# A change to a kernel

A Trainium2 kernel in Tile for eight cores. Each change is traced through the code before it is run; then its result is given, and at the end why.

## The inputs

From the reference program:

~~~python
kernel_name = 'mk_prb_d1_jaxref_r4_a9d5df'
~~~

The reference program's inputs, by name, type and shape, before any split over the cores:

~~~text
L0_attn_x: bfloat16 [8, 512, 256]
L0_attn_ln1_g: bfloat16 [256]
L0_attn_ln1_b: bfloat16 [256]
L0_attn_ln2_g: bfloat16 [256]
L0_attn_ln2_b: bfloat16 [256]
L0_attn_att_time_mix: bfloat16 [1, 1, 256]
L0_attn_att_combined_mix: bfloat16 [1, 1, 256]
L0_attn_time_decay: bfloat16 [256]
L0_attn_time_first: bfloat16 [256]
L0_attn_Wk: bfloat16 [256, 256]
L0_attn_Wv: bfloat16 [256, 256]
L0_attn_Wr: bfloat16 [256, 256]
L0_attn_Wo: bfloat16 [256, 256]
L0_attn_ffn_time_mix: bfloat16 [1, 1, 256]
L0_attn_ffn_combined_mix: bfloat16 [1, 1, 256]
L0_attn_Fk: bfloat16 [1024, 256]
L0_attn_Fv: bfloat16 [256, 1024]
L0_attn_Fr: bfloat16 [256, 256]
L0_ffn_norm_weight: bfloat16 [256]
L0_ffn_router_weight: bfloat16 [16, 256]
L0_ffn_router_bias: bfloat16 [16]
L0_ffn_fc1_weight: bfloat16 [16, 1024, 256]
L0_ffn_fc1_bias: bfloat16 [16, 1024]
L0_ffn_fc2_weight: bfloat16 [16, 256, 1024]
L0_ffn_fc2_bias: bfloat16 [16, 256]
~~~

## The kernel

This version passes the check below. Parts that the changes do not touch are left out, as marked.

~~~python
import numpy as np
import concourse.bass as bass
from concourse import mybir
BF = mybir.dt.bfloat16
F32 = mybir.dt.float32
I32 = mybir.dt.int32
U32 = mybir.dt.uint32
A = mybir.AluOpType
AF = mybir.ActivationFunctionType
AX = mybir.AxisListType
RG = [list(range(8))]
EPS = 1e-5
ROUNDS = 6
MESH = ("core_a", "core_b", "hbm")
def input_shard_spec():
    return {
        "L0_attn_x": (MESH, None, None),
        "L0_ffn_fc1_weight": (MESH, None, None),
        "L0_ffn_fc1_bias": (MESH, None),
        "L0_ffn_fc2_weight": (MESH, None, None),
        "L0_ffn_fc2_bias": (MESH, None),
    }
def kernel(tc, ins, outs):
    nc = tc.nc
    out = outs[0]
    V, S_, G, T, SY = nc.vector, nc.scalar, nc.gpsimd, nc.tensor, nc.sync
    with tc.sbuf_pool(name="cst", bufs=1) as cp, tc.sbuf_pool(name="wk", bufs=1) as wp, \
            tc.sbuf_pool(name="rot", bufs=2) as rp, tc.psum_pool(name="ps", bufs=2) as pp:
        def ps_tp():
            return pp.tile([128, 1024], BF, name="tp")
        def ps_sm():
            return pp.tile([128, 512], F32, name="sm")
        def ps_tk():
            return pp.tile([128, 512], F32, name="tk")
        def ps_mm():
            return pp.tile([128, 512], F32, name="mm")
        ET = mybir.EngineType
        F16 = mybir.dt.float16
        x = wp.tile([128, 4, 256], BF, name="x")
        SY.dma_start(out=x[:], in_=ins["L0_attn_x"][0].rearrange("(i p) f -> p i f", p=128))
        rw = cp.tile([16, 256], BF, name="rw")
        SY.dma_start(out=rw[:], in_=ins["L0_ffn_router_weight"][:, :])
        nw16 = cp.tile([16, 256], BF, name="nw16")
        SY.dma_start(out=nw16[:], in_=ins["L0_ffn_norm_weight"][:].unsqueeze(0).broadcast_to([16, 256]))
        def load_w(name, nb, cols, src):
            t = wp.tile([128, nb, cols], BF, name=name)
            SY.dma_start(out=t[:], in_=src.rearrange("(b p) f -> p b f", p=128))
            return t
        wk_n = load_w("wk_n", 2, 256, ins["L0_attn_Wk"][:, :])
        wv_n = load_w("wv_n", 2, 256, ins["L0_attn_Wv"][:, :])
        wnat = wp.tile([128, 4, 2048], BF, name="wnat", tag="big16")
        f1_n = [wnat[:, e].rearrange("p (b f) -> p b f", b=8) for e in range(2)]
        f2_n = [wnat[:, 2 + e].rearrange("p (b f) -> p b f", b=2) for e in range(2)]
        def load_f2(e):
            SY.dma_start(out=f2_n[e], in_=ins["L0_ffn_fc2_weight"][e].rearrange("(b p) f -> p b f", p=128))
        load_f2(0)
# ... lines 57 to 59 left out
        NV = len(vnames)
        vrow = cp.tile([NV, 256], BF, name="vrow")
# ... lines 62 to 65 left out
        b1row = cp.tile([16, 128], BF, name="b1row")
# ... lines 67 to 71 left out
        rb = cp.tile([128, 16], BF, name="rb")
# ... lines 73 to 77 left out
        b2row = cp.tile([1, 2, 256], BF, name="b2row")
# ... lines 79 to 81 left out
        idf = cp.tile([128, 128], F32, name="idf")
        V.memset(idf[:], 1.0)
        G.affine_select(idf[:], idf[:], pattern=[[-1, 128]], compare_op=A.is_equal, fill=0.0, base=0, channel_multiplier=1)
        tiny = cp.tile([128, 1], F32, name="tiny")
        V.memset(tiny[:], 1e-37)
        warm = cp.tile([128, 1], F32, name="warm")
        S_.activation(warm[:], tiny[:], AF.Exp)
        mhalf = cp.tile([128, 4], F32, name="mhalf")
        V.memset(mhalf[:], -0.5)
        phalf = cp.tile([16, 1], F32, name="phalf")
        V.memset(phalf[:], 0.5)
        onesb = cp.tile([128, 128], BF, name="onesb")
        V.memset(onesb[:], 1.0)
        onesf = cp.tile([128, 128], F32, name="onesf")
        V.memset(onesf[:], 1.0)
        eb = cp.tile([128, 128], F16, name="eb")
# ... lines 98 to 100 left out
        pidx = cp.tile([128, 1], I32, name="pidx")
        G.iota(pidx[:], pattern=[[0, 1]], base=0, channel_multiplier=1)
        rsel = []
        for h in range(2):
            t = cp.tile([16, 2, 4, 16], F32, name=f"rsel{h}")
# ... lines 106 to 109 left out
        em = cp.tile([128, 2], F32, name="em")
        V.memset(em[:], 1.0)
        G.affine_select(em[:], em[:], pattern=[[-64, 2]], compare_op=A.is_equal, fill=0.0, base=0, channel_multiplier=1)
        tri = cp.tile([128, 128], BF, name="tri")
        G.affine_select(tri[:], onesb[:], pattern=[[1, 128]], compare_op=A.is_ge, fill=0.0, base=0, channel_multiplier=-1)
        isl = rp.tile([128, 64], I32, name="isl", bufs=1)
        G.iota(isl[:], pattern=[[1, 64]], base=1, channel_multiplier=0)
        d0 = cp.tile([128, 64], F32, name="d0")
        V.memset(d0[:], 1.0)
        V.memset(d0[:, 32:33], 0.0)
        idb = cp.tile([128, 128], BF, name="idb")
        V.tensor_copy(idb[:], idf[:])
        jint = cp.tile([128, 1], I32, name="jint")
        V.tensor_scalar(out=jint[:], in0=pidx[:], scalar1=15, scalar2=None, op0=A.bitwise_and)
        gint = cp.tile([128, 1], I32, name="gint")
        V.tensor_scalar(out=gint[:], in0=pidx[:], scalar1=63, scalar2=None, op0=A.bitwise_and)
        jcol = cp.tile([128, 1], F32, name="jcol")
        V.tensor_copy(jcol[:], jint[:])
        gcol = cp.tile([128, 1], F32, name="gcol")
        V.tensor_copy(gcol[:], gint[:])
        bm = cp.tile([128, 1], F32, name="bm")
        V.tensor_scalar(out=bm[:], in0=gcol[:], scalar1=15.5, scalar2=None, op0=A.is_le)
        jp = cp.tile([128, 1], F32, name="jp")
        V.tensor_scalar(out=jp[:], in0=jcol[:], scalar1=0.5, scalar2=None, op0=A.is_ge)
        V.tensor_tensor(out=bm[:], in0=bm[:], in1=jp[:], op=A.mult)
        jt = cp.tile([128, 128], F32, name="jt")
        V.tensor_scalar(out=jt[:], in0=onesf[:], scalar1=jcol[:], scalar2=None, op0=A.mult)
        X1 = wp.tile([128, 2, 514], F32, name="X1")
        Ai = wp.tile([128, 2, 513], F32, name="Ai")
        Bi = wp.tile([128, 2, 513], F32, name="Bi")
        X3 = wp.tile([128, 2, 514], BF, name="X3")
# ... lines 141 to 145 left out
        sl_io = cp.tile([128, 64, 16], BF, name="sl_io")
# ... lines 147 to 151 left out
        xT = wp.tile([128, 2, 512], BF, name="xT")
        S_.copy(xT[:].rearrange("p k t -> p (k t)"), xtp[:])
        st = wp.tile([128, 4, 6], F32, name="st")
        mv = wp.tile([128, 4, 2], F32, name="mv")
# ... lines 156 to 159 left out
        vv = wp.tile([128, 4], F32, name="vv")
        V.tensor_scalar(out=vv[:], in0=mv[:, :, 1], scalar1=1.0 + EPS, scalar2=EPS * EPS, op0=A.mult, op1=A.add)
        s = wp.tile([128, 4], F32, name="s")
        G.tensor_tensor(out=s[:], in0=vv[:], in1=mhalf[:], op=A.pow)
        wp16 = wp.tile([16, 256], F32, name="wp16")
        V.tensor_tensor(out=wp16[:], in0=rw[:], in1=nw16[:], op=A.mult)
# ... lines 166 to 170 left out
        whl = wp.tile([128, 2, 2, 16], BF, name="whl")
        wtv = wtp[:, 0:32].rearrange("p (k e) -> p k e", k=2)
        V.tensor_copy(whl[:, :, 0, :], wtv)
        V.tensor_tensor(out=whl[:, :, 1, :], in0=wtv, in1=whl[:, :, 0, :], op=A.subtract)
        sq = wp.tile([16, 256], F32, name="sq")
        ss = wp.tile([16, 1], F32, name="ss")
        S_.activation(sq[:], wp16[:], AF.Square, accum_out=ss[:])
        bnd = wp.tile([16, 1], F32, name="bnd")
        G.tensor_tensor(out=bnd[:], in0=ss[:], in1=phalf[:], op=A.pow)
        sj = cp.tile([128, 128], F16, name="sj")
        V.scalar_tensor_tensor(out=sj[:], in0=sjp[:, 0:128], scalar=jcol[:], in1=eb[:], op0=A.is_equal, op1=A.mult)
        sjh = cp.tile([128, 128], F16, name="sjh")
        V.tensor_scalar(out=sjh[:], in0=sj[:], scalar1=-0.5, scalar2=None, op0=A.mult)
# ... lines 184 to 191 left out
        L = wp.tile([128, 4, 16], F32, name="L")
        mW = wp.tile([128, 4, 16], F32, name="mW")
        def b4(ap):
            return ap.unsqueeze(2).broadcast_to([128, 4, 16])
        def b16(ap):
            return ap.unsqueeze(1).broadcast_to([128, 4, 16])
        V.tensor_tensor(out=mW[:], in0=b4(mv[:, :, 0]), in1=b16(swp[:, 0:16]), op=A.mult)
        V.tensor_tensor(out=L[:], in0=lgp[:, 0:64].rearrange("p (i e) -> p i e", i=4), in1=mW[:], op=A.subtract)
        V.tensor_tensor(out=L[:], in0=L[:], in1=b4(s[:]), op=A.mult)
        lt = wp.tile([16, 514], F32, name="lt")
        V.tensor_scalar(out=lt[:, 512:513], in0=bnd[:], scalar1=-16.16, scalar2=None, op0=A.mult)
        V.tensor_scalar(out=lt[:, 513:514], in0=bnd[:], scalar1=32.32 / 16.0, scalar2=None, op0=A.mult)
# ... lines 204 to 208 left out
        lr = wp.tile([16, 514], F32, name="lr")
        with tc.collective(replica_groups=RG, shared_outs=[lr[:]], sems=1) as cc:
            (rv,) = cc.sems
            inc = cc.remote_dma_broadcast_einops(lr[:], lt[:], remote_sem=rv, rearrange="R (S e) f -> S (R e) f")
            cc.wait_inc(rv, inc, acquire=[lr[:]])
        vc = cp.tile([128, 48], F32, name="vc")
        def vec(n, k):
            return vc[:, k * 16 + n:k * 16 + n + 1]
        def tr_unit(o, nat, c0, n, blocks, scale=None, eng="a"):
            tp = ps_tp()
            for q, (k, b) in enumerate(blocks[c0:c0 + n]):
                T.transpose(tp[:, q * 128:(q + 1) * 128], nat[:, b, k * 128:(k + 1) * 128], idb[:])
            of = o[:].rearrange("p k c -> p (k c)")[:, c0 * 128:(c0 + n) * 128]
            src = tp[:, 0:n * 128]
            if scale is None:
                (V.tensor_copy if eng == "v" else S_.copy)(of, src)
            elif eng == "v":
                V.tensor_scalar(out=of, in0=src, scalar1=scale, scalar2=None, op0=A.mult)
            else:
                S_.activation(of, src, AF.Copy, scale=scale)
        def tr_units(name, nat, nb, nk, scale=None, eng="aa"):
            o = wp.tile([128, nk, nb * 128], BF, name=name)
            blocks = [(k, b) for k in range(nk) for b in range(nb)]
            us = []
            for n_, c0 in enumerate(range(0, len(blocks), 8)):
                sc = scale(n_) if callable(scale) else scale
                us.append(lambda c0=c0, sc=sc, en=eng[n_ % 2]: tr_unit(o, nat, c0, min(8, len(blocks)), blocks, sc, en))
            return o, us
        wkT, u_wk = tr_units("wkT", wk_n, 2, 2)
        wvT, u_wv = tr_units("wvT", wv_n, 2, 2)
        wrT, u_wr = tr_units("wrT", wr_n, 2, 2)
        woT, u_wo = tr_units("woT", wo_n, 2, 2, scale=0.5)
        fkT, u_fk = tr_units("fkT", fk_n, 8, 2, eng="av")
        frT, u_fr = tr_units("frT", fr_n, 2, 2)
        fvT, u_fv = tr_units("fvT", fv_n, 2, 8, scale=0.5, eng="av")
        f1T, f2T, u_f1, u_f2 = [], [], [], []
        for e in range(2):
            o, u = tr_units(f"f1T{e}", f1_n[e], 8, 2, scale=lambda k: vec(10, k), eng="av")
            f1T.append(o)
            u_f1 += u
            o, u = tr_units(f"f2T{e}", f2_n[e], 2, 8, eng="av")
            f2T.append(o)
            u_f2 += u
        ns = wp.tile([128, 4], F32, name="ns")
        zf = wp.tile([128, 4, 256], F32, name="zf", tag="t4a")
        z = wp.tile([128, 4, 256], BF, name="z")
        zl = wp.tile([128, 4, 256], BF, name="zl")
        c1 = cp.tile([128, 2, 2], F32, name="c1")
        ed = cp.tile([128, 2], F32, name="ed")
        eu = cp.tile([128, 2], F32, name="eu")
        def u_z():
            V.scalar_tensor_tensor(out=ns[:], in0=mv[:, :, 0], scalar=-1.0, in1=s[:], op0=A.mult, op1=A.mult)
            for i in range(4):
                G.tensor_scalar(out=zf[:, i, :], in0=x[:, i, :], scalar1=s[:, i:i + 1], scalar2=ns[:, i:i + 1], op0=A.mult, op1=A.add)
            for i in range(4):
                V.tensor_scalar(out=z[:, i, :], in0=x[:, i, :], scalar1=s[:, i:i + 1], scalar2=ns[:, i:i + 1], op0=A.mult, op1=A.add)
            for i in range(4):
                G.tensor_tensor(out=zl[:, i, :], in0=zf[:, i, :], in1=z[:, i, :], op=A.subtract)
        def u_vec():
            vtp = ps_tp()
            for k in range(2):
                T.transpose(vtp[:, k * 16:k * 16 + NV], vrow[:, k * 128:(k + 1) * 128], idb[0:NV, 0:NV])
            T.transpose(vtp[:, 32:48], b1row[:], idb[0:16, 0:16])
            for k in range(2):
                V.tensor_copy(vc[:, k * 16:k * 16 + NV], vtp[:, k * 16:k * 16 + NV])
            V.tensor_copy(vc[:, 32:48], vtp[:, 32:48])
            for k in range(2):
                S_.activation(ed[:, k:k + 1], vec(4, k), AF.Exp)
                S_.activation(eu[:, k:k + 1], vec(5, k), AF.Exp)
            S_.activation(ed[:], ed[:], AF.Exp, scale=-1.0)
            for blk, (tmi, cmi) in enumerate([(2, 3), (8, 9)]):
                for k in range(2):
                    V.tensor_scalar(out=c1[:, blk, k:k + 1], in0=vec(tmi, k), scalar1=-1.0, scalar2=1.0, op0=A.mult, op1=A.add)
                V.tensor_tensor(out=c1[:, blk, 0:1], in0=c1[:, blk, 0:1], in1=vec(cmi, 0), op=A.add)
        X1b = wp.tile([128, 2, 512], BF, name="X1b")
        xmf = wp.tile([128, 2, 512], F32, name="xmf", tag="t4b")
        xm = wp.tile([128, 2, 512], BF, name="xm")
        xml = wp.tile([128, 2, 512], BF, name="xml")
        kk = wp.tile([128, 2, 512], F32, name="kk")
        kv = wp.tile([128, 2, 512], F32, name="kv")
        th = wp.tile([128, 2, 512], BF, name="th")
        ys = wp.tile([128, 2, 512], BF, name="ys")
        z2 = wp.tile([128, 4, 256], BF, name="z2")
        st2 = wp.tile([128, 4, 6], F32, name="st2")
        mv2 = wp.tile([128, 4, 2], F32, name="mv2")
        s2 = wp.tile([128, 4], F32, name="s2")
        ns2 = wp.tile([128, 4], F32, name="ns2")
        vv2 = wp.tile([128, 4], F32, name="vv2")
        xm2 = wp.tile([128, 2, 512], BF, name="xm2")
        k2 = wp.tile([128, 8, 512], BF, name="k2")
        th2 = wp.tile([128, 4, 256], BF, name="th2")
        sk = wp.tile([128, 4, 256], F32, name="sk")
        def mix_parts(xo, X, blk, tmi, cmi, dt):
            t0 = rp.tile([128, 512], dt, name=f"mixt{blk}")
            G.tensor_scalar(out=t0[:], in0=X[:, 0, 1:513], scalar1=vec(tmi, 0), scalar2=0.0, op0=A.mult, op1=A.add)
            t1 = rp.tile([128, 512], dt, name=f"mixt{blk}")
            G.tensor_scalar(out=t1[:], in0=X[:, 1, 1:513], scalar1=vec(tmi, 1), scalar2=0.0, op0=A.mult, op1=A.add)
            yield
            V.scalar_tensor_tensor(out=xo[:, 0, :], in0=X[:, 0, 0:512], scalar=c1[:, blk, 0:1], in1=t0[:], op0=A.mult, op1=A.add)
            yield
            u_ = rp.tile([128, 512], dt, name=f"mixu{blk}", bufs=1)
            V.scalar_tensor_tensor(out=u_[:], in0=X[:, 1, 0:512], scalar=c1[:, blk, 1:2], in1=t1[:], op0=A.mult, op1=A.add)
            yield
            V.scalar_tensor_tensor(out=xo[:, 1, :], in0=X[:, 1, 2:514], scalar=vec(cmi, 1), in1=u_[:], op0=A.mult, op1=A.add)
            yield
        def att1():
            for k in range(2):
                zp = ps_mm()
                for i in range(4):
                    for n, part in enumerate((z, zl)):
                        T.matmul(zp[:, i * 128:(i + 1) * 128], part[:, i, k * 128:(k + 1) * 128], idb[:], start=n == 0, stop=n == 1)
                S_.activation(X1[:, k, 1:513], zp[:], AF.Identity, scale=vec(0, k), bias=vec(1, k))
                V.tensor_scalar(out=X1b[:, k, :], in0=zp[:], scalar1=vec(0, k), scalar2=vec(1, k), op0=A.mult, op1=A.add)
                yield
            yield from mix_parts(xmf, X1, 0, 2, 3, F32)
            for k in range(2):
                V.tensor_copy(xm[:, k, :], xmf[:, k, :])
                G.tensor_tensor(out=xml[:, k, :], in0=xmf[:, k, :], in1=xm[:, k, :], op=A.subtract)
            yield
            for m in range(2):
                vp = ps_mm()
                for k in range(2):
                    T.matmul(vp[:], wvT[:, k, m * 128:(m + 1) * 128], xm[:, k, :], start=k == 0, stop=k == 1)
                kp = ps_mm()
                for n, (part, k) in enumerate([(xm, 0), (xm, 1), (xml, 0), (xml, 1)]):
                    T.matmul(kp[:], wkT[:, k, m * 128:(m + 1) * 128], part[:, k, :], start=n == 0, stop=n == 3)
                yield
                km = rp.tile([128, 512], F32, name="km", bufs=1)
                V.tensor_scalar(out=km[:], in0=kp[:], scalar1=60.0, scalar2=None, op0=A.min)
                S_.activation(kk[:, m, :], km[:], AF.Exp)
                yield
                V.tensor_tensor(out=kv[:, m, :], in0=vp[:], in1=kk[:, m, :], op=A.mult)
                yield
                V.tensor_tensor_scan(out=Bi[:, m, 1:513], data0=ed[:, m:m + 1].broadcast_to([128, 512]), data1=kk[:, m, :],
                                     initial=0.0, op0=A.mult, op1=A.add)
                yield
                den = rp.tile([128, 512], F32, name="den", bufs=1)
                V.scalar_tensor_tensor(out=den[:], in0=kk[:, m, :], scalar=eu[:, m:m + 1], in1=Bi[:, m, 0:512], op0=A.mult, op1=A.add)
                rec = rp.tile([128, 512], F32, name="rec")
                for c in range(4):
                    V.reciprocal(out=rec[:, c * 128:(c + 1) * 128], in_=den[:, c * 128:(c + 1) * 128])
                    yield
                V.tensor_tensor_scan(out=Ai[:, m, 1:513], data0=ed[:, m:m + 1].broadcast_to([128, 512]), data1=kv[:, m, :],
                                     initial=0.0, op0=A.mult, op1=A.add)
                yield
                num = rp.tile([128, 512], F32, name="num")
                V.scalar_tensor_tensor(out=num[:], in0=kv[:, m, :], scalar=eu[:, m:m + 1], in1=Ai[:, m, 0:512], op0=A.mult, op1=A.add)
                G.tensor_tensor(out=num[:], in0=num[:], in1=rec[:], op=A.mult)
                nums.append(num)
                yield
        nums = []
        def att2():
            for m in range(2):
                rpz = ps_mm()
                for k in range(2):
                    T.matmul(rpz[:], wrT[:, k, m * 128:(m + 1) * 128], xm[:, k, :], start=k == 0, stop=k == 1)
                S_.activation(th[:, m, :], rpz[:], AF.Tanh, scale=0.5)
                yield
                V.scalar_tensor_tensor(out=ys[:, m, :], in0=th[:, m, :], scalar=1.0, in1=nums[m][:], op0=A.add, op1=A.mult)
                yield
            ops = []
            for h in range(2):
                op = ps_mm()
                ops.append(op)
                for i2 in range(2):
                    i = 2 * h + i2
                    reg = op[:, i2 * 256:(i2 + 1) * 256]
                    for k in range(2):
                        T.matmul(reg, ys[:, k, i * 128:(i + 1) * 128], woT[:, k, :], start=k == 0, stop=False)
                    for k in range(2):
                        T.matmul(op[:, i2 * 256 + k * 128:i2 * 256 + (k + 1) * 128], X1b[:, k, i * 128:(i + 1) * 128], idb[:],
                                 start=False, stop=k == 1)
            for i in range(4):
                V.bn_stats(st2[:, i, :], ops[i // 2][:, (i % 2) * 256:(i % 2 + 1) * 256])
            yield
            for i in range(4):
                V.bn_aggr(mv2[:, i, :], st2[:, i, :])
            V.tensor_scalar(out=vv2[:], in0=mv2[:, :, 1], scalar1=EPS, scalar2=None, op0=A.add)
            G.tensor_tensor(out=s2[:], in0=vv2[:], in1=mhalf[:], op=A.pow)
            yield
            V.scalar_tensor_tensor(out=ns2[:], in0=mv2[:, :, 0], scalar=-1.0, in1=s2[:], op0=A.mult, op1=A.mult)
            for i in range(4):
                reg = ops[i // 2][:, (i % 2) * 256:(i % 2 + 1) * 256]
                if i % 2:
                    V.tensor_scalar(out=z2[:, i, :], in0=reg, scalar1=s2[:, i:i + 1], scalar2=ns2[:, i:i + 1], op0=A.mult, op1=A.add)
                else:
                    S_.activation(z2[:, i, :], reg, AF.Identity, scale=s2[:, i:i + 1], bias=ns2[:, i:i + 1])
            yield
            ztp2 = ps_tp()
            for i in range(4):
                for k in range(2):
                    T.transpose(ztp2[:, k * 512 + i * 128:k * 512 + (i + 1) * 128], z2[:, i, k * 128:(k + 1) * 128], idb[:])
            S_.activation(X3[:, 0, 1:513], ztp2[:, 0:512], AF.Identity, scale=vec(6, 0), bias=vec(7, 0))
            V.tensor_scalar(out=X3[:, 1, 1:513], in0=ztp2[:, 512:1024], scalar1=vec(6, 1), scalar2=vec(7, 1), op0=A.mult, op1=A.add)
            yield
            yield from mix_parts(xm2, X3, 1, 8, 9, BF)
        def att3():
            for f in range(8):
                fp = ps_mm()
                for k in range(2):
                    T.matmul(fp[:], fkT[:, k, f * 128:(f + 1) * 128], xm2[:, k, :], start=k == 0, stop=k == 1)
                yield
                rl = rp.tile([128, 512], BF, name="rl")
                V.tensor_scalar(out=rl[:], in0=fp[:], scalar1=0.0, scalar2=None, op0=A.max)
                G.tensor_tensor(out=k2[:, f, :], in0=rl[:], in1=rl[:], op=A.mult)
                yield
            for h in range(2):
                rp2 = ps_mm()
                for i2 in range(2):
                    i = 2 * h + i2
                    for k in range(2):
                        T.matmul(rp2[:, i2 * 256:(i2 + 1) * 256], xm2[:, k, i * 128:(i + 1) * 128], frT[:, k, :], start=k == 0, stop=k == 1)
                S_.activation(th2[:, 2 * h:2 * h + 2, :].rearrange("p a f -> p (a f)"), rp2[:], AF.Tanh, scale=0.5)
                yield
                vp2 = ps_mm()
                for i2 in range(2):
                    i = 2 * h + i2
                    for f in range(8):
                        T.matmul(vp2[:, i2 * 256:(i2 + 1) * 256], k2[:, f, i * 128:(i + 1) * 128], fvT[:, f, :], start=f == 0, stop=f == 7)
                yield
                V.scalar_tensor_tensor(out=sk[:, 2 * h:2 * h + 2, :].rearrange("p a f -> p (a f)"),
                                       in0=th2[:, 2 * h:2 * h + 2, :].rearrange("p a f -> p (a f)"), scalar=1.0,
                                       in1=vp2[:], op0=A.add, op1=A.mult)
                yield
        def run(g, n=10 ** 6):
            for _ in range(n):
                try:
                    next(g)
                except StopIteration:
                    return
        g1, g2, g3 = att1(), att2(), att3()
        u_z()
        u_wk[0]()
        u_wv[0]()
        u_vec()
        Lb = wp.tile([128, 4, 16], F32, name="Lb")
        mx = wp.tile([128, 4], F32, name="mx")
        pe = wp.tile([128, 4, 16], F32, name="pe")
        V.tensor_tensor(out=Lb[:], in0=L[:], in1=b16(rb[:]), op=A.add)
        V.tensor_reduce(out=mx[:], in_=Lb[:], axis=AX.X, op=A.max)
        V.tensor_tensor(out=Lb[:], in0=Lb[:], in1=b4(mx[:]), op=A.subtract)
        S_.activation(pe[:], Lb[:], AF.Exp)
        P0, P1 = ps_tk(), ps_tk()
        rs0 = rsel[0][:].rearrange("r a b c -> r (a b c)")
        rs1 = rsel[1][:].rearrange("r a b c -> r (a b c)")
        ini = ps_sm()
        T.matmul(ini[:, 0:2], rs0, lr[:, 512:514], start=True, stop=True)
        T.matmul(P0[:], rs0, lr[:, 0:512], start=True, stop=True)
        T.matmul(P1[:], rs1, lr[:, 0:512], start=True, stop=True)
        tkp = ps_sm()
        for i in range(4):
            T.transpose(tkp[:, i * 16:(i + 1) * 16], lr[:, i * 128:(i + 1) * 128], idf[0:16, 0:16])
        ltk = wp.tile([128, 2, 8, 4], F32, name="ltk")
        V.tensor_copy(ltk[:].rearrange("p e r i -> p i r e"), tkp[:, 0:64].rearrange("p (i r e) -> p i r e", i=4, r=8))
        step = wp.tile([128, ROUNDS], F32, name="step")
        J = wp.tile([128, ROUNDS], F32, name="J")
        lo = wp.tile([128, ROUNDS], F32, name="lo")
        lj = wp.tile([128, ROUNDS], F32, name="lj")
        thr = wp.tile([128, ROUNDS], F32, name="thr")
        V.tensor_copy(lo[:, 0:1], ini[:, 0:1])
        V.scalar_tensor_tensor(out=thr[:, 0:1], in0=jcol[:], scalar=ini[:, 1:2], in1=lo[:, 0:1], op0=A.mult, op1=A.add)
        for r in range(ROUNDS):
            V.tensor_scalar(out=step[:, r:r + 1], in0=ini[:, 1:2], scalar1=1.0 / 16 ** r, scalar2=None, op0=A.mult)
        V.tensor_scalar(out=J[:], in0=step[:], scalar1=jcol[:], scalar2=None, op0=A.mult)
        stE = wp.tile([128, 2], F32, name="stE")
        V.tensor_scalar(out=stE[:], in0=em[:], scalar1=step[:, ROUNDS - 1:ROUNDS], scalar2=None, op0=A.mult)
        cD = wp.tile([128, ROUNDS], F16, name="cD")
        cA = wp.tile([128, ROUNDS], F16, name="cA")
        bb = wp.tile([128, ROUNDS], F16, name="bb")
        loE = wp.tile([128, 2], F32, name="loE")
        re = wp.tile([128, 2], F32, name="re")
        def fill_round(r):
            run(g1, 1)
            [u_wr[0], u_f2[0], u_f2[1], u_f2[2], u_f2[3], u_f1[0]][r]()
        fills = [lambda r=r: fill_round(r) for r in range(ROUNDS)]
        run(g1, 1)
        for r in range(ROUNDS):
            jk = rp.tile([128, 512], BF, name="jk")
            jk2 = rp.tile([128, 512], BF, name="jk2")
            with nc.allow_low_precision(reason="integers up to 512"):
                V.tensor_scalar(out=jk[:], in0=P0[:], scalar1=thr[:, r:r + 1], scalar2=None, op0=A.is_ge, op1=A.add,
                                accum_out=cD[:, r:r + 1])
                S_.activation(jk2[:], P1[:], AF.Sign, bias=thr[:, r:r + 1], scale=-1.0, accum_out=cA[:, r:r + 1])
            cnt = ps_sm()
            T.matmul(cnt[:, 0:1], sj[:], cD[:, r:r + 1], start=True, stop=False)
            T.matmul(cnt[:, 0:1], sjh[:], cA[:, r:r + 1], start=False, stop=True)
            if r + 1 < ROUNDS:
                V.tensor_tensor(out=lj[:, r + 1:r + 2], in0=J[:, r + 1:r + 2], in1=lo[:, r:r + 1], op=A.add)
            else:
                V.tensor_scalar(out=loE[:], in0=em[:], scalar1=lo[:, r:r + 1], scalar2=None, op0=A.mult)
            V.scalar_tensor_tensor(out=bb[:, r:r + 1], in0=cnt[:, 0:1], scalar=-768.0, in1=bm[:], op0=A.is_ge, op1=A.mult)
            npz = ps_sm()
            T.matmul(npz[:, 0:1], eb[:], bb[:, r:r + 1], start=True, stop=True)
            fills[r]()
            if r + 1 < ROUNDS:
                V.scalar_tensor_tensor(out=thr[:, r + 1:r + 2], in0=npz[:, 0:1], scalar=step[:, r:r + 1], in1=lj[:, r + 1:r + 2],
                                       op0=A.mult, op1=A.add)
                V.scalar_tensor_tensor(out=lo[:, r + 1:r + 2], in0=npz[:, 0:1], scalar=step[:, r:r + 1], in1=lo[:, r:r + 1],
# ... lines 507 to 511 left out
        mask = wp.tile([128, 64], BF, name="mask")
        V.tensor_tensor(out=mask[:].rearrange("p (e c) -> p e c", e=2), in0=ltk[:].rearrange("p e r i -> p e (r i)"),
                        in1=t2p[:, 0:2].unsqueeze(2).broadcast_to([128, 2, 32]), op=A.is_ge)
# ... lines 515 to 517 left out
        inc_t = wp.tile([128, 64], F32, name="inc_t")
        V.tensor_tensor_scan(out=inc_t[:], data0=d0[:], data1=wpp[:, 64:128], initial=0.0, op0=A.mult, op1=A.add)
        exc = wp.tile([128, 2, 8, 4], F32, name="exc")
        exf = exc[:].rearrange("p e r i -> p (e r i)")
        V.tensor_tensor(out=exf, in0=inc_t[:], in1=wpp[:, 64:128], op=A.subtract)
        pos = wp.tile([128, 64], F32, name="pos")
        V.tensor_tensor(out=pos[:], in0=exf, in1=wpp[:, 0:64], op=A.add)
        sel = wp.tile([128, 64], F32, name="sel")
        V.scalar_tensor_tensor(out=sel[:], in0=pos[:], scalar=256.0, in1=mask[:], op0=A.is_le, op1=A.mult)
        loc = wp.tile([128, 64], F32, name="loc")
        V.tensor_tensor(out=loc[:].rearrange("p (a i) -> p a i", i=4), in0=pos[:].rearrange("p (a i) -> p a i", i=4),
                        in1=exc[:].rearrange("p e r i -> p (e r) i")[:, :, 0:1].broadcast_to([128, 16, 4]), op=A.subtract)
        cms = wp.tile([128, 8, 4, 2], BF, name="cms")
        V.tensor_tensor(out=cms[:].rearrange("p r i e -> p e r i"), in0=loc[:].rearrange("p (e r i) -> p e r i", e=2, r=8),
                        in1=sel[:].rearrange("p (e r i) -> p e r i", e=2, r=8), op=A.mult)
        cmr = wp.tile([128, 8, 4, 2], BF, name="cmr")
        with tc.collective(replica_groups=RG, shared_outs=[cmr[:]], sems=1) as cc:
            (rv,) = cc.sems
            inc = cc.remote_dma_broadcast_einops(cmr[:], cms[:], remote_sem=rv, rearrange="R p S i e -> S p R i e")
            cc.wait_inc(rv, inc, acquire=[cmr[:]])
        run(g1, 3)
        u_f1[1]()
        u_f1[2]()
        cm = wp.tile([128, 4, 16], BF, name="cm")
        V.tensor_copy(cm[:].rearrange("p i (r e) -> p r i e", e=2), cmr[:])
        SM = wp.tile([128, 4, 64, 16], BF, name="SM")
        dp = [[ps_tk() for _ in range(2)], [ps_sm() for _ in range(2)]]
        for i in range(4):
            V.tensor_tensor(out=SM[:, i], in0=sl_io[:], in1=cm[:, i, :].unsqueeze(1).broadcast_to([128, 64, 16]), op=A.is_equal)
            for k in range(2):
                for h in range(2):
                    T.matmul(dp[k][h][:], z[:, i, k * 128:(k + 1) * 128],
                             SM[:, i, h * 32:(h + 1) * 32, :].rearrange("p l c -> p (l c)"), start=i == 0, stop=i == 3)
        xs_ = wp.tile([128, 8, 2, 2, 64], BF, name="xs_")
        for k in range(2):
            for h in range(2):
                o_ = xs_[:, :, k, :, h * 32:(h + 1) * 32]
                i_ = dp[k][h][:].rearrange("p (l r e) -> p r e l", r=8, e=2)
                if h == 0:
                    S_.copy(o_, i_)
                else:
                    V.tensor_copy(o_, i_)
        xr = wp.tile([128, 8, 2, 2, 64], BF, name="xr")
        with tc.collective(replica_groups=RG, shared_outs=[xr[:]], sems=1) as cc:
            (rv,) = cc.sems
            inc = cc.remote_dma_broadcast_einops(xr[:].rearrange("p r k e l -> p r (k e l)"), xs_[:].rearrange("p r k e l -> p r (k e l)"),
                                                 remote_sem=rv, rearrange="R p S f -> S p R f")
            cc.wait_inc(rv, inc, acquire=[xr[:]])
        run(g1)
        u_f1[3]()
        u_wo[0]()
        u_fk[0]()
        u_fk[1]()
        u_fr[0]()
        u_fv[0]()
        u_fv[1]()
        gp = wp.tile([128, 4, 16], F32, name="gp")
        msk = wp.tile([128, 4, 16], F32, name="msk")
        V.tensor_scalar(out=msk[:], in0=cm[:], scalar1=0.0, scalar2=None, op0=A.is_gt)
        V.tensor_tensor(out=gp[:], in0=pe[:], in1=msk[:], op=A.mult)
        gs = wp.tile([128, 4], F32, name="gs")
        V.tensor_reduce(out=gs[:], in_=gp[:], axis=AX.X, op=A.add)
        V.tensor_scalar(out=gs[:], in0=gs[:], scalar1=1e-37, scalar2=None, op0=A.max)
        V.reciprocal(out=gs[:], in_=gs[:])
        gb = wp.tile([128, 4, 16], BF, name="gb")
        V.tensor_tensor(out=gb[:], in0=gp[:], in1=b4(gs[:]), op=A.mult)
        ST = wp.tile([128, 4, 8, 128], BF, name="ST")
        def u_st(i):
            (G if i % 2 else V).tensor_tensor(out=SM[:, i], in0=SM[:, i], in1=gb[:, i, :].unsqueeze(1).broadcast_to([128, 64, 16]), op=A.mult)
            sv = SM[:, i].rearrange("p l (r e) -> p e l r", e=2)
            stp = ps_tp()
            for n in range(8):
                T.transpose(stp[:, n * 128:(n + 1) * 128], sv[:, n // 4, (n % 4) * 16:(n % 4 + 1) * 16, :], idb[:])
            V.tensor_copy(ST[:, i].rearrange("p n t -> p (n t)"), stp[:])
        ysend = wp.tile([128, 4, 2, 256], BF, name="ysend", tag="t4a")
        def fc2(e, m2):
            yp = ps_sm()
            for mi_ in range(2):
                mt = 2 * m2 + mi_
                reg = yp[:, mi_ * 256:(mi_ + 1) * 256]
                T.matmul(reg, onesb[0:1, :], b2row[:, e, :], start=True, stop=False)
                for f in range(8):
                    T.matmul(reg, hall[:, e, f, mt * 128:(mt + 1) * 128], f2T[e][:, f, :], start=False, stop=f == 7)
            V.tensor_copy(ysend[:, m2 * 2:m2 * 2 + 2, e, :], yp[:].rearrange("p (m f) -> p m f", m=2))
        hall = wp.tile([128, 2, 8, 512], BF, name="hall", tag="big16")
        for e in range(2):
            h_ = hall[:, e]
            for f in range(8):
                hp = ps_tk()
                for k in range(2):
                    T.matmul(hp[:], f1T[e][:, k, f * 128:(f + 1) * 128], xr[:, :, k, e, :], start=k == 0, stop=k == 1)
                S_.activation(h_[:, f, :].rearrange("p (l r) -> p r l", r=8), hp[:].rearrange("p (r l) -> p r l", r=8), AF.Gelu, bias=vc[:, 32 + e * 8 + f:33 + e * 8 + f])
                if e == 0:
                    run(g2, 2)
                else:
                    if f in (2, 5):
                        fc2(0, f // 3)
                    run(g3, 1)
        fc2(1, 0)
        fc2(1, 1)
        yr = wp.tile([128, 4, 2, 256], BF, name="yr", tag="t4b")
        with tc.collective(replica_groups=RG, shared_outs=[yr[:]], sems=1) as cc:
            (rv,) = cc.sems
            inc = cc.remote_dma_broadcast_einops(yr[:], ysend[:], remote_sem=rv, rearrange="R (l S) m e f -> S (l R) m e f")
            cc.wait_inc(rv, inc, acquire=[yr[:]])
        run(g2)
        run(g3)
        for i in range(4):
            u_st(i)
        fin = wp.tile([128, 4, 256], BF, name="fin")
        for h in range(2):
            ap_ = ps_mm()
            for i2 in range(2):
                i = 2 * h + i2
# ... lines 632 to 641 left out
        fa = wp.tile([128, 8, 4, 256], BF, name="fa", tag="big16")
# ... lines 643 to 650 left out
~~~

## The check

Each version is built for the chip and then run in the instruction-level simulator with its race detector on. The run must end, and the outputs must be finite and agree with the reference within bounds. A version can fail by a data race, a semaphore race, a deadlock, NaN or inf, wrong values, a read of memory that it has not written, or a refusal by the build. The simulator fills memory that was never written with NaN and refuses most reads of bytes that still belong to an earlier tile. Tile gives a tile its slot at its first write; tiles of one tag take their slots in the order in which the code first writes them, while other ready work may be reordered; a deadlock over slots is found when the kernel is built.

## Change 1, to the kernel above

~~~diff
--- before.py
+++ after.py
@@ -84,6 +84,8 @@
         G.affine_select(idf[:], idf[:], pattern=[[-1, 128]], compare_op=A.is_equal, fill=0.0, base=0, channel_multiplier=1)
         tiny = cp.tile([128, 1], F32, name="tiny")
         V.memset(tiny[:], 1e-37)
+        c60 = cp.tile([128, 1], F32, name="c60")
+        V.memset(c60[:], 60.0)
         warm = cp.tile([128, 1], F32, name="warm")
         S_.activation(warm[:], tiny[:], AF.Exp)
         mhalf = cp.tile([128, 4], F32, name="mhalf")
@@ -243,10 +245,10 @@
         fvT, u_fv = tr_units("fvT", fv_n, 2, 8, scale=0.5, eng="av")
         f1T, f2T, u_f1, u_f2 = [], [], [], []
         for e in range(2):
-            o, u = tr_units(f"f1T{e}", f1_n[e], 8, 2, scale=lambda k: vec(10, k), eng="av")
+            o, u = tr_units(f"f1T{e}", f1_n[e], 8, 2, scale=lambda k: vec(10, k), eng="aa")
             f1T.append(o)
             u_f1 += u
-            o, u = tr_units(f"f2T{e}", f2_n[e], 2, 8, eng="av")
+            o, u = tr_units(f"f2T{e}", f2_n[e], 2, 8, eng="aa")
             f2T.append(o)
             u_f2 += u
         ns = wp.tile([128, 4], F32, name="ns")
@@ -259,11 +261,10 @@
         def u_z():
             V.scalar_tensor_tensor(out=ns[:], in0=mv[:, :, 0], scalar=-1.0, in1=s[:], op0=A.mult, op1=A.mult)
             for i in range(4):
-                G.tensor_scalar(out=zf[:, i, :], in0=x[:, i, :], scalar1=s[:, i:i + 1], scalar2=ns[:, i:i + 1], op0=A.mult, op1=A.add)
-            for i in range(4):
-                V.tensor_scalar(out=z[:, i, :], in0=x[:, i, :], scalar1=s[:, i:i + 1], scalar2=ns[:, i:i + 1], op0=A.mult, op1=A.add)
-            for i in range(4):
-                G.tensor_tensor(out=zl[:, i, :], in0=zf[:, i, :], in1=z[:, i, :], op=A.subtract)
+                S_.activation(zf[:, i, :], x[:, i, :], AF.Identity, scale=s[:, i:i + 1], bias=ns[:, i:i + 1])
+            for i in range(4):
+                V.tensor_copy(z[:, i, :], zf[:, i, :])
+                V.tensor_tensor(out=zl[:, i, :], in0=zf[:, i, :], in1=z[:, i, :], op=A.subtract)
         def u_vec():
             vtp = ps_tp()
             for k in range(2):
@@ -311,61 +312,64 @@
             yield
             V.scalar_tensor_tensor(out=xo[:, 1, :], in0=X[:, 1, 2:514], scalar=vec(cmi, 1), in1=u_[:], op0=A.mult, op1=A.add)
             yield
-        def att1():
-            for k in range(2):
-                zp = ps_mm()
-                for i in range(4):
-                    for n, part in enumerate((z, zl)):
-                        T.matmul(zp[:, i * 128:(i + 1) * 128], part[:, i, k * 128:(k + 1) * 128], idb[:], start=n == 0, stop=n == 1)
-                S_.activation(X1[:, k, 1:513], zp[:], AF.Identity, scale=vec(0, k), bias=vec(1, k))
-                V.tensor_scalar(out=X1b[:, k, :], in0=zp[:], scalar1=vec(0, k), scalar2=vec(1, k), op0=A.mult, op1=A.add)
-                yield
-            yield from mix_parts(xmf, X1, 0, 2, 3, F32)
+        def x1(k):
+            zp = ps_mm()
+            for i in range(4):
+                for n, part in enumerate((z, zl)):
+                    T.matmul(zp[:, i * 128:(i + 1) * 128], part[:, i, k * 128:(k + 1) * 128], idb[:], start=n == 0, stop=n == 1)
+            S_.activation(X1[:, k, 1:513], zp[:], AF.Identity, scale=vec(0, k), bias=vec(1, k))
+        def xmcopy():
             for k in range(2):
                 V.tensor_copy(xm[:, k, :], xmf[:, k, :])
                 G.tensor_tensor(out=xml[:, k, :], in0=xmf[:, k, :], in1=xm[:, k, :], op=A.subtract)
-            yield
+                G.tensor_copy(X1b[:, k, :], X1[:, k, 1:513])
+        vps, recs = {}, {}
+        def vr_mm(m):
+            rpz = ps_mm()
+            for k in range(2):
+                T.matmul(rpz[:], wrT[:, k, m * 128:(m + 1) * 128], xm[:, k, :], start=k == 0, stop=k == 1)
+            S_.activation(th[:, m, :], rpz[:], AF.Tanh, scale=0.5)
+            vps[m] = ps_mm()
+            for k in range(2):
+                T.matmul(vps[m][:], wvT[:, k, m * 128:(m + 1) * 128], xm[:, k, :], start=k == 0, stop=k == 1)
+        def k_mm(m):
+            kp = ps_mm()
+            for n, (part, k) in enumerate([(xm, 0), (xm, 1), (xml, 0), (xml, 1)]):
+                T.matmul(kp[:], wkT[:, k, m * 128:(m + 1) * 128], part[:, k, :], start=n == 0, stop=n == 3)
+            km = rp.tile([128, 512], F32, name="km", bufs=1)
+            S_.activation(km[:], kp[:], AF.Relu, scale=-1.0, bias=c60[:])
+            S_.activation(kk[:, m, :], km[:], AF.Exp, scale=-1.0, bias=c60[:])
+        def wkv(m):
+            V.tensor_tensor(out=kv[:, m, :], in0=vps[m][:], in1=kk[:, m, :], op=A.mult)
+            G.tensor_scalar(out=th[:, m, :], in0=th[:, m, :], scalar1=1.0, scalar2=1.0, op0=A.mult, op1=A.add)
+            yield
+            V.tensor_tensor_scan(out=Bi[:, m, 1:513], data0=ed[:, m:m + 1].broadcast_to([128, 512]), data1=kk[:, m, :],
+                                 initial=0.0, op0=A.mult, op1=A.add)
+            yield
+            den = rp.tile([128, 512], F32, name="den", bufs=1)
+            V.scalar_tensor_tensor(out=den[:], in0=kk[:, m, :], scalar=eu[:, m:m + 1], in1=Bi[:, m, 0:512], op0=A.mult, op1=A.add)
+            yield
+            V.tensor_tensor_scan(out=Ai[:, m, 1:513], data0=ed[:, m:m + 1].broadcast_to([128, 512]), data1=kv[:, m, :],
+                                 initial=0.0, op0=A.mult, op1=A.add)
+            num = rp.tile([128, 512], F32, name="num")
+            G.tensor_scalar(out=num[:], in0=kv[:, m, :], scalar1=eu[:, m:m + 1], scalar2=0.0, op0=A.mult, op1=A.add)
+            G.tensor_tensor(out=num[:], in0=num[:], in1=Ai[:, m, 0:512], op=A.add)
+            G.tensor_tensor(out=num[:], in0=num[:], in1=th[:, m, :], op=A.mult)
+            yield
+            rec = rp.tile([128, 512], F32, name="rec")
+            for c in range(4):
+                V.reciprocal(out=rec[:, c * 128:(c + 1) * 128], in_=den[:, c * 128:(c + 1) * 128])
+                if c < 3:
+                    yield
+            V.tensor_tensor(out=ys[:, m, :], in0=num[:], in1=rec[:], op=A.mult)
+            yield
+        def att1():
             for m in range(2):
-                vp = ps_mm()
-                for k in range(2):
-                    T.matmul(vp[:], wvT[:, k, m * 128:(m + 1) * 128], xm[:, k, :], start=k == 0, stop=k == 1)
-                kp = ps_mm()
-                for n, (part, k) in enumerate([(xm, 0), (xm, 1), (xml, 0), (xml, 1)]):
-                    T.matmul(kp[:], wkT[:, k, m * 128:(m + 1) * 128], part[:, k, :], start=n == 0, stop=n == 3)
-                yield
-                km = rp.tile([128, 512], F32, name="km", bufs=1)
-                V.tensor_scalar(out=km[:], in0=kp[:], scalar1=60.0, scalar2=None, op0=A.min)
-                S_.activation(kk[:, m, :], km[:], AF.Exp)
-                yield
-                V.tensor_tensor(out=kv[:, m, :], in0=vp[:], in1=kk[:, m, :], op=A.mult)
-                yield
-                V.tensor_tensor_scan(out=Bi[:, m, 1:513], data0=ed[:, m:m + 1].broadcast_to([128, 512]), data1=kk[:, m, :],
-                                     initial=0.0, op0=A.mult, op1=A.add)
-                yield
-                den = rp.tile([128, 512], F32, name="den", bufs=1)
-                V.scalar_tensor_tensor(out=den[:], in0=kk[:, m, :], scalar=eu[:, m:m + 1], in1=Bi[:, m, 0:512], op0=A.mult, op1=A.add)
-                rec = rp.tile([128, 512], F32, name="rec")
-                for c in range(4):
-                    V.reciprocal(out=rec[:, c * 128:(c + 1) * 128], in_=den[:, c * 128:(c + 1) * 128])
-                    yield
-                V.tensor_tensor_scan(out=Ai[:, m, 1:513], data0=ed[:, m:m + 1].broadcast_to([128, 512]), data1=kv[:, m, :],
-                                     initial=0.0, op0=A.mult, op1=A.add)
-                yield
-                num = rp.tile([128, 512], F32, name="num")
-                V.scalar_tensor_tensor(out=num[:], in0=kv[:, m, :], scalar=eu[:, m:m + 1], in1=Ai[:, m, 0:512], op0=A.mult, op1=A.add)
-                G.tensor_tensor(out=num[:], in0=num[:], in1=rec[:], op=A.mult)
-                nums.append(num)
-                yield
-        nums = []
+                if m:
+                    vr_mm(1)
+                    k_mm(1)
+                yield from wkv(m)
         def att2():
-            for m in range(2):
-                rpz = ps_mm()
-                for k in range(2):
-                    T.matmul(rpz[:], wrT[:, k, m * 128:(m + 1) * 128], xm[:, k, :], start=k == 0, stop=k == 1)
-                S_.activation(th[:, m, :], rpz[:], AF.Tanh, scale=0.5)
-                yield
-                V.scalar_tensor_tensor(out=ys[:, m, :], in0=th[:, m, :], scalar=1.0, in1=nums[m][:], op0=A.add, op1=A.mult)
-                yield
             ops = []
             for h in range(2):
                 op = ps_mm()
@@ -409,7 +413,10 @@
                     T.matmul(fp[:], fkT[:, k, f * 128:(f + 1) * 128], xm2[:, k, :], start=k == 0, stop=k == 1)
                 yield
                 rl = rp.tile([128, 512], BF, name="rl")
-                V.tensor_scalar(out=rl[:], in0=fp[:], scalar1=0.0, scalar2=None, op0=A.max)
+                if f % 4 == 3:
+                    V.tensor_scalar(out=rl[:], in0=fp[:], scalar1=0.0, scalar2=None, op0=A.max)
+                else:
+                    S_.activation(rl[:], fp[:], AF.Relu)
                 G.tensor_tensor(out=k2[:, f, :], in0=rl[:], in1=rl[:], op=A.mult)
                 yield
             for h in range(2):
@@ -437,17 +444,20 @@
                 except StopIteration:
                     return
         g1, g2, g3 = att1(), att2(), att3()
+        u_wk[0]()
         u_z()
-        u_wk[0]()
+        u_vec()
+        u_f2[0]()
         u_wv[0]()
-        u_vec()
+        x1(0)
         Lb = wp.tile([128, 4, 16], F32, name="Lb")
         mx = wp.tile([128, 4], F32, name="mx")
         pe = wp.tile([128, 4, 16], F32, name="pe")
-        V.tensor_tensor(out=Lb[:], in0=L[:], in1=b16(rb[:]), op=A.add)
-        V.tensor_reduce(out=mx[:], in_=Lb[:], axis=AX.X, op=A.max)
-        V.tensor_tensor(out=Lb[:], in0=Lb[:], in1=b4(mx[:]), op=A.subtract)
-        S_.activation(pe[:], Lb[:], AF.Exp)
+        def u_pe():
+            V.tensor_tensor(out=Lb[:], in0=L[:], in1=b16(rb[:]), op=A.add)
+            V.tensor_reduce(out=mx[:], in_=Lb[:], axis=AX.X, op=A.max)
+            V.tensor_tensor(out=Lb[:], in0=Lb[:], in1=b4(mx[:]), op=A.subtract)
+            S_.activation(pe[:], Lb[:], AF.Exp)
         P0, P1 = ps_tk(), ps_tk()
         rs0 = rsel[0][:].rearrange("r a b c -> r (a b c)")
         rs1 = rsel[1][:].rearrange("r a b c -> r (a b c)")
@@ -455,11 +465,6 @@
         T.matmul(ini[:, 0:2], rs0, lr[:, 512:514], start=True, stop=True)
         T.matmul(P0[:], rs0, lr[:, 0:512], start=True, stop=True)
         T.matmul(P1[:], rs1, lr[:, 0:512], start=True, stop=True)
-        tkp = ps_sm()
-        for i in range(4):
-            T.transpose(tkp[:, i * 16:(i + 1) * 16], lr[:, i * 128:(i + 1) * 128], idf[0:16, 0:16])
-        ltk = wp.tile([128, 2, 8, 4], F32, name="ltk")
-        V.tensor_copy(ltk[:].rearrange("p e r i -> p i r e"), tkp[:, 0:64].rearrange("p (i r e) -> p i r e", i=4, r=8))
         step = wp.tile([128, ROUNDS], F32, name="step")
         J = wp.tile([128, ROUNDS], F32, name="J")
         lo = wp.tile([128, ROUNDS], F32, name="lo")
@@ -467,21 +472,33 @@
         thr = wp.tile([128, ROUNDS], F32, name="thr")
         V.tensor_copy(lo[:, 0:1], ini[:, 0:1])
         V.scalar_tensor_tensor(out=thr[:, 0:1], in0=jcol[:], scalar=ini[:, 1:2], in1=lo[:, 0:1], op0=A.mult, op1=A.add)
-        for r in range(ROUNDS):
-            V.tensor_scalar(out=step[:, r:r + 1], in0=ini[:, 1:2], scalar1=1.0 / 16 ** r, scalar2=None, op0=A.mult)
-        V.tensor_scalar(out=J[:], in0=step[:], scalar1=jcol[:], scalar2=None, op0=A.mult)
         stE = wp.tile([128, 2], F32, name="stE")
-        V.tensor_scalar(out=stE[:], in0=em[:], scalar1=step[:, ROUNDS - 1:ROUNDS], scalar2=None, op0=A.mult)
         cD = wp.tile([128, ROUNDS], F16, name="cD")
         cA = wp.tile([128, ROUNDS], F16, name="cA")
         bb = wp.tile([128, ROUNDS], F16, name="bb")
         loE = wp.tile([128, 2], F32, name="loE")
         re = wp.tile([128, 2], F32, name="re")
-        def fill_round(r):
-            run(g1, 1)
-            [u_wr[0], u_f2[0], u_f2[1], u_f2[2], u_f2[3], u_f1[0]][r]()
-        fills = [lambda r=r: fill_round(r) for r in range(ROUNDS)]
-        run(g1, 1)
+        ltk = wp.tile([128, 2, 8, 4], F32, name="ltk")
+        gx = mix_parts(xmf, X1, 0, 2, 3, F32)
+        def p0():
+            x1(1)
+            u_f2[1]()
+            run(gx, 1)
+        def u_tk():
+            tkp = ps_sm()
+            for i in range(4):
+                T.transpose(tkp[:, i * 16:(i + 1) * 16], lr[:, i * 128:(i + 1) * 128], idf[0:16, 0:16])
+            V.tensor_copy(ltk[:].rearrange("p e r i -> p i r e"), tkp[:, 0:64].rearrange("p (i r e) -> p i r e", i=4, r=8))
+        def p1():
+            u_tk()
+            u_wr[0]()
+            u_f2[2]()
+        def p4():
+            vr_mm(0)
+            u_pe()
+        nop = lambda: None
+        dfill = [nop, nop, lambda: run(gx, 1), lambda: run(gx, 1), lambda: run(gx, 1), xmcopy]
+        fills = [p0, p1, u_f2[3], u_f1[0], u_f1[1], p4]
         for r in range(ROUNDS):
             jk = rp.tile([128, 512], BF, name="jk")
             jk2 = rp.tile([128, 512], BF, name="jk2")
@@ -489,6 +506,12 @@
                 V.tensor_scalar(out=jk[:], in0=P0[:], scalar1=thr[:, r:r + 1], scalar2=None, op0=A.is_ge, op1=A.add,
                                 accum_out=cD[:, r:r + 1])
                 S_.activation(jk2[:], P1[:], AF.Sign, bias=thr[:, r:r + 1], scale=-1.0, accum_out=cA[:, r:r + 1])
+            if r == 0:
+                for q in range(ROUNDS):
+                    V.tensor_scalar(out=step[:, q:q + 1], in0=ini[:, 1:2], scalar1=1.0 / 16 ** q, scalar2=None, op0=A.mult)
+                V.tensor_scalar(out=J[:], in0=step[:], scalar1=jcol[:], scalar2=None, op0=A.mult)
+                V.tensor_scalar(out=stE[:], in0=em[:], scalar1=step[:, ROUNDS - 1:ROUNDS], scalar2=None, op0=A.mult)
+            dfill[r]()
             cnt = ps_sm()
             T.matmul(cnt[:, 0:1], sj[:], cD[:, r:r + 1], start=True, stop=False)
             T.matmul(cnt[:, 0:1], sjh[:], cA[:, r:r + 1], start=False, stop=True)
@@ -535,9 +558,10 @@
             (rv,) = cc.sems
             inc = cc.remote_dma_broadcast_einops(cmr[:], cms[:], remote_sem=rv, rearrange="R p S i e -> S p R i e")
             cc.wait_inc(rv, inc, acquire=[cmr[:]])
-        run(g1, 3)
-        u_f1[1]()
+        k_mm(0)
         u_f1[2]()
+        u_f1[3]()
+        run(g1, 1)
         cm = wp.tile([128, 4, 16], BF, name="cm")
         V.tensor_copy(cm[:].rearrange("p i (r e) -> p r i e", e=2), cmr[:])
         SM = wp.tile([128, 4, 64, 16], BF, name="SM")
@@ -548,6 +572,7 @@
                 for h in range(2):
                     T.matmul(dp[k][h][:], z[:, i, k * 128:(k + 1) * 128],
                              SM[:, i, h * 32:(h + 1) * 32, :].rearrange("p l c -> p (l c)"), start=i == 0, stop=i == 3)
+        run(g1, 1)
         xs_ = wp.tile([128, 8, 2, 2, 64], BF, name="xs_")
         for k in range(2):
             for h in range(2):
@@ -563,14 +588,10 @@
             inc = cc.remote_dma_broadcast_einops(xr[:].rearrange("p r k e l -> p r (k e l)"), xs_[:].rearrange("p r k e l -> p r (k e l)"),
                                                  remote_sem=rv, rearrange="R p S f -> S p R f")
             cc.wait_inc(rv, inc, acquire=[xr[:]])
-        run(g1)
-        u_f1[3]()
         u_wo[0]()
+        run(g1, 3)
         u_fk[0]()
         u_fk[1]()
-        u_fr[0]()
-        u_fv[0]()
-        u_fv[1]()
         gp = wp.tile([128, 4, 16], F32, name="gp")
         msk = wp.tile([128, 4, 16], F32, name="msk")
         V.tensor_scalar(out=msk[:], in0=cm[:], scalar1=0.0, scalar2=None, op0=A.is_gt)
@@ -608,12 +629,17 @@
                     T.matmul(hp[:], f1T[e][:, k, f * 128:(f + 1) * 128], xr[:, :, k, e, :], start=k == 0, stop=k == 1)
                 S_.activation(h_[:, f, :].rearrange("p (l r) -> p r l", r=8), hp[:].rearrange("p (r l) -> p r l", r=8), AF.Gelu, bias=vc[:, 32 + e * 8 + f:33 + e * 8 + f])
                 if e == 0:
-                    run(g2, 2)
+                    run(g1, 1)
+                    if f in (2, 3, 4):
+                        [u_fr[0], u_fv[0], u_fv[1]][f - 2]()
                 else:
                     if f in (2, 5):
                         fc2(0, f // 3)
-                    run(g3, 1)
+                    run(g1, 1)
+        run(g1)
+        run(g2, 1)
         fc2(1, 0)
+        run(g2, 3)
         fc2(1, 1)
         yr = wp.tile([128, 4, 2, 256], BF, name="yr", tag="t4b")
         with tc.collective(replica_groups=RG, shared_outs=[yr[:]], sems=1) as cc:
~~~

### Trace

1. The hunks, in the diff's order.
 - `c60`: a new [128,1] F32 tile in `cst`.
 - `f1T`/`f2T` copies: both engines letters become "a" (ScalarE).
 - `u_z`: `zf` on ScalarE, `z` copied from `zf`, `zl` on VectorE.
 - `att1`: split into `x1`, `xmcopy`, `vr_mm`, `k_mm`, `wkv`. Touches mm PSUM tiles, `X1b`, `km`, `th`, `num`, `rec`, `ys`.
 - `att2`: loses its `th`/`ys` loop.
 - `att3`: ReLU on ScalarE for six of eight f.
 - Prologue: reordered, `u_pe` deferred.
 - Search rounds: `tkp`, `step`, `J`, `stE` moved; `dfill` and `fills` rewritten.
 - After the collectives: g1, f1, fr and fv units moved.
 - Expert loop: `g1` replaces `g2` and `g3`; `g2` runs around `fc2(1, ·)`.

2. `c60` and the clamp. `V.memset(c60[:], 60.0)` precedes every use as a [128,1] bias on ScalarE. `km` = relu(60 − kp), then exp(60 − km) = exp(min(kp, 60)). That equals the old clamp. Forming 60 − kp in fp32 adds an absolute error of a few 1e-6, so about that relative error in `kk`. No fault.

3. Unit counts. `f1T{e}` has 2·8 = 16 blocks, giving two units per e, and `u_f1` has four. `f2T{e}` likewise, so `u_f2` has four. Calls: `u_f2[0]` in the prologue, [1] in `p0`, [2] in `p1`, [3] in `fills[2]`; `u_f1[0]`, [1] in `fills[3]`, `fills[4]`; [2], [3] after the second collective. Each is called exactly once. The scaled ones need `vc`, written by `u_vec()` earlier. All reads of `wnat` come before `hall`, which shares tag `big16`, is first written. The loads of `f1_n` and the remaining `f2_n` lie in omitted lines that the change does not touch.

4. `u_z`. `S_.activation(zf..., AF.Identity, scale=s, bias=ns)` uses pointer operands, which the Trainium skill's ScalarE page allows. `ns` is written in the line before. `z` is `zf` rounded, and `zl` is the remainder, so z + zl still represents `zf`. Closed.

5. Is `X1` whole before the mix reads it? `x1(0)` runs after `u_vec()` and `u_z()`. `p0` calls `x1(1)` and then `run(gx, 1)`, which writes t0 from X[:,0] and t1 from X[:,1]. The three `dfill` calls at r = 2, 3, 4 emit `xo[:, 0, :]`, `u_`, `xo[:, 1, :]`. At r = 5 `xmcopy` reads both halves of `xmf`. Four yields, four calls; closed. The border columns of `X1` depend on omitted lines, with the read ranges unchanged.

6. `xmcopy` puts `X1b` on GpSimd from `X1[:, k, 1:513]`: both operands are in SBUF, so PSUM is not touched. All new `G` operations in `wkv` use `th`, `kv`, `num`, `Ai`, `eu`, also SBUF. Legal.

7. Slots of sm in the rounds. `ini` first, then cnt0. At r = 0 the `step` lines read `ini` before `cnt = ps_sm()`; npz0 therefore takes `ini`'s slot after its last reader. At r = 1: cnt1, npz1, then `p1` writes `tkp`, while npz1 is not yet read. Does `tkp` block? With two slots it takes cnt1's, whose last reader is the `bb` line above. Then `thr` reads npz1, cnt2 takes `tkp`'s slot, already read by the `ltk` copy, and npz2 takes npz1's. No cycle. Rounds 2 to 5 alternate as before.

8. Values in the rounds: `step` and `J` are written within r = 0 before `lj[:, 1:2]` reads J and `thr[:, 1:2]` reads step. `thr[:, 0:1]` uses `ini` directly. `stE` is written at r = 0, and `ltk` at r = 1, before `mask`. Closed.

9. Slots of mm. `x1(0)`, `x1(1)`: one tile each, read at once. At r = 5 `vr_mm(0)` writes rpz and `vps[0]`; `wrT` was built in `p1`, `wvT` in the prologue. `vps[0]` stays live until `wkv(0)`. `k_mm(0)` after the collective writes kp, taking rpz's slot, which the Tanh has read. `run(g1, 1)` then reads `vps[0]`. Any mm use in the omitted lines between would matter; the printed neighbours there use sm and tk, and nothing printed shows an mm tile. Not followed further.

10. Trips of `g1`. `wkv` yields after kv, Bi, den, num, three reciprocals, and ys: 8 per m, 16 in all. Calls: 1, 1, 3, then eight in e = 0 (total 13). Step 9, with `vr_mm(1)` and `k_mm(1)`, falls at f = 3; mm sequence rpz, `vps[1]`, kp again reuses only a read slot, and `vps[1]` is read in the same step. e = 1 ends the generator; further `next` calls return through StopIteration. `run(g1)` leaves `ys` complete.

11. Arithmetic of `wkv`: num = (eu·kv + Ai)·(1 + tanh), then times 1/den. This is the old product reordered. `th` is now rounded to bf16 after adding 1; a relative error near 2^-9, comparable to the bf16 rounding of `ys`. `th` is written by Tanh before the in-place add in each m. `den` and `km` have one slot: den(0)'s last reciprocal precedes den(1).

12. `att2` starts after `run(g1)`. Its two `ops` tiles live through `z2`; `fc2(1, 0)` between uses sm. `woT` exists from `u_wo[0]()`. `run(g2, 3)` reaches the X3 write using one tp tile; `run(g2)` finishes the mix; `run(g3)` follows, with `fkT`, `frT`, `fvT` built. ReLU to `rl` is an ordinary ScalarE PSUM read.

13. Shared tags: `ysend` reuses `zf` (last read in `u_z`), `yr` reuses `xmf` (last read in `xmcopy`). `pe` is written in `p4` before `gp`. Tile orders all these by tracked accesses.

14. Weighing: no fault found in the printed lines. The riskiest new access is `vps[0]`, held across a collective; `V.tensor_tensor(out=kv[:, m, :], in0=vps[m][:]...)` reads it before a third later mm tile is written, since only kp comes between in the printed code. The remaining doubt is the omitted lines. A pass is expected.

Verdict before the run: it passes the check (chance of passing: 88 in 100).

### Result

The version passed the check.

## Why change 1 passed

A near version read memory that it had not written, or went out of bounds:

~~~text
concourse.bass_interp.WorkerFailure: Worker process crashed during simulation: 1 (exit code 1), 2 (exit code 1), 4 (exit code 1), 5 (exit code 1), 6 (exit code 1), 7 (exit code 1), 8 (exit code 1)
Worker 1 raised RuntimeError: Attempt to read data for sbuf tensor X1_207 (id: 45) accessed memory that's uninitialized
(The other workers' errors are in this exception's `raised`, and on stderr.)
~~~

From that version to this one:

~~~diff
--- before.py
+++ after.py
@@ -466,9 +466,4 @@
         T.matmul(P0[:], rs0, lr[:, 0:512], start=True, stop=True)
         T.matmul(P1[:], rs1, lr[:, 0:512], start=True, stop=True)
-        tkp = ps_sm()
-        for i in range(4):
-            T.transpose(tkp[:, i * 16:(i + 1) * 16], lr[:, i * 128:(i + 1) * 128], idf[0:16, 0:16])
-        ltk = wp.tile([128, 2, 8, 4], F32, name="ltk")
-        V.tensor_copy(ltk[:].rearrange("p e r i -> p i r e"), tkp[:, 0:64].rearrange("p (i r e) -> p i r e", i=4, r=8))
         step = wp.tile([128, ROUNDS], F32, name="step")
         J = wp.tile([128, ROUNDS], F32, name="J")
@@ -484,4 +479,5 @@
         loE = wp.tile([128, 2], F32, name="loE")
         re = wp.tile([128, 2], F32, name="re")
+        ltk = wp.tile([128, 2, 8, 4], F32, name="ltk")
         gx = mix_parts(xmf, X1, 0, 2, 3, F32)
         def p0():
@@ -489,5 +485,11 @@
             u_f2[1]()
             run(gx, 1)
+        def u_tk():
+            tkp = ps_sm()
+            for i in range(4):
+                T.transpose(tkp[:, i * 16:(i + 1) * 16], lr[:, i * 128:(i + 1) * 128], idf[0:16, 0:16])
+            V.tensor_copy(ltk[:].rearrange("p e r i -> p i r e"), tkp[:, 0:64].rearrange("p (i r e) -> p i r e", i=4, r=8))
         def p1():
+            u_tk()
             u_wr[0]()
             u_f2[2]()
@@ -506,6 +508,6 @@
                 S_.activation(jk2[:], P1[:], AF.Sign, bias=thr[:, r:r + 1], scale=-1.0, accum_out=cA[:, r:r + 1])
             if r == 0:
-                for r in range(ROUNDS):
-                    V.tensor_scalar(out=step[:, r:r + 1], in0=ini[:, 1:2], scalar1=1.0 / 16 ** r, scalar2=None, op0=A.mult)
+                for q in range(ROUNDS):
+                    V.tensor_scalar(out=step[:, q:q + 1], in0=ini[:, 1:2], scalar1=1.0 / 16 ** q, scalar2=None, op0=A.mult)
                 V.tensor_scalar(out=J[:], in0=step[:], scalar1=jcol[:], scalar2=None, op0=A.mult)
                 V.tensor_scalar(out=stE[:], in0=em[:], scalar1=step[:, ROUNDS - 1:ROUNDS], scalar2=None, op0=A.mult)
~~~

The place that could most easily break is the first round of the search, because the change puts a second Python loop inside `for r in range(ROUNDS)`. The near version wrote that inner loop as `for r in range(ROUNDS)`. Python loops share the function's scope, so after it r is 5 for the rest of that trip. `dfill[r]()` then picks `xmcopy` and `fills[r]()` picks `p4`, so `p0` never runs. `p0` alone holds `x1(1)`, the only printed call that fills `X1[:, 1, 1:513]`, and the first `run(gx, 1)`.

The message, "Attempt to read data for sbuf tensor X1_207", fits. In code order that half is read first by the k = 1 copy in `xmcopy`, `G.tensor_copy(X1b[:, k, :], X1[:, k, 1:513])`, and then by the `t1` line in `mix_parts`; the message names no instruction. The same rebinding also makes `xmcopy` read `xmf`, and the first `cnt` matmul read `cD[:, 5:6]`, before any write; the message reports only `X1`.

Here `for q in range(ROUNDS)` leaves r at 0. Trip 0 runs `nop` and `p0`; `gx` advances in trips 0, 2, 3 and 4; `xmcopy` comes in trip 5. The rule comes from the code and Python's scoping. The near diff also moves `tkp`, whose placement has no part in the `X1` read. `X1b` and the fills are then complete before use.

On a chip. No chip run of this version is shown, and a pass in the simulator leaves that open.

The trace in hindsight. Steps 5 and 8 decided it: `p0` supplies `x1(1)` in trip 0, and `step`, `J`, `stE` are written there. Both took r as 0 without noting that q preserves it.
Step 7 holds: after ini, the sequence is cnt0, npz0, cnt1, npz1, tkp, cnt2, npz2; tkp takes cnt1's slot, cnt2 takes tkp's, whose reader, the `ltk` copy, comes before `thr` and `lo` on VectorE, and npz2 takes npz1's.
Step 9: "kp, taking rpz's slot" checks: order rpz, `vps[0]`, kp.
Step 10 recounts to 8 yields per m, 13 trips by the end of e = 0.

Steps 5 and 9 leaned on omitted lines for `X1` borders and mm tiles; the pass settles both for the simulator.

To carry over. When a change moves a Python loop inside another and indexes later calls by the outer variable, check that the inner loop does not rebind it, and count which filler calls then run.
